# A change to a kernel

A Trainium2 kernel in Tile for eight cores. Each change is traced through the code before it is run; then its result is given, and at the end why.

## The inputs

From the reference program:

~~~python
kernel_name = 'mk_seq_preln_d2_jaxref_r4_616591'
~~~

The reference program's inputs, by name, type and shape, before any split over the cores:

~~~text
L0_attn_x: bfloat16 [4, 512, 1024]
L0_ffn_W_base: bfloat16 [1024, 1024]
L0_ffn_b_base: bfloat16 [1024]
L0_ffn_W_gate: bfloat16 [8, 1024]
L0_ffn_A: bfloat16 [8, 16, 1024]
L0_ffn_B: bfloat16 [8, 1024, 16]
L1_attn_wq_a: bfloat16 [256, 1024]
L1_attn_q_a_ln_w: bfloat16 [256]
L1_attn_wq_b: bfloat16 [4096, 256]
L1_attn_wkv_a: bfloat16 [128, 1024]
L1_attn_kv_a_ln_w: bfloat16 [64]
L1_attn_wkv_b: bfloat16 [6144, 64]
L1_attn_wo: bfloat16 [1024, 4096]
L1_ffn_W: bfloat16 [1024, 1024]
L1_ffn_b: bfloat16 [1024]
L1_ffn_A: bfloat16 [8, 16, 1024]
L1_ffn_B: bfloat16 [8, 1024, 16]
L1_ffn_router_W: bfloat16 [8, 1024]
L1_ffn_router_b: bfloat16 [8]
~~~

## The kernel

This version passes the check below. Parts that the changes do not touch are left out, as marked.

~~~python
import math
import ml_dtypes
import numpy as np
import concourse.bass as bass
from concourse import mybir
BF = mybir.dt.bfloat16
FH = mybir.dt.float16
F32 = mybir.dt.float32
I32 = mybir.dt.int32
# ... lines 10 to 16 stand in the diff
def input_shard_spec():
    return {
        "L0_ffn_W_base": (W8, None),
        "L0_ffn_W_gate": (None, W8),
        "L0_ffn_A": (None, None, W8),
        "L0_ffn_B": (None, W8, None),
        "L1_attn_wq_a": (None, W8),
        "L1_attn_wkv_a": (None, W8),
        "L1_attn_wq_b": (W8, None),
        "L1_attn_wkv_b": (W8, None),
        "L1_attn_wo": (None, W8),
        "L1_ffn_W": (W8, None),
        "L1_ffn_A": (None, None, W8),
        "L1_ffn_B": (None, W8, None),
        "L1_ffn_router_W": (None, W8),
    }
def _rope_tables():
    dim, base, factor = 64, 10000.0, 128.0
    def corr(r):
        return dim * math.log(2048 / (r * 2 * math.pi)) / (2 * math.log(base))
    low = max(math.floor(corr(32.0)), 0)
    high = min(math.ceil(corr(1.0)), dim - 1)
    hi = high + 0.001 if low == high else float(high)
    ramp = np.clip((np.arange(dim // 2, dtype=np.float32) - low) / (hi - low), 0.0, 1.0)
    keep = 1.0 - ramp
    extra = 1.0 / base ** (np.arange(0, dim, 2, dtype=np.float32) / dim)
    inv = extra / factor * (1.0 - keep) + extra * keep
    fr = np.outer(np.arange(512, dtype=np.float32), inv)
    emb = np.concatenate([fr, fr], -1)
    return np.cos(emb).astype(np.float32), np.sin(emb).astype(np.float32)
def _tables():
# ... lines 48 to 50 left out
    for k, (n, m) in enumerate(pairs):
# ... lines 52 to 64 left out
    m64 = np.zeros((128, 4, 16), np.float32)
    par = np.zeros((128, 128), np.float32)
    for i in range(128):
        h, q = i // 16, i % 16
        m64[i, h // 2, q] = 1.0
        par[i, (h % 2) * 64:(h % 2) * 64 + 64] = 1.0
    ch = np.concatenate([np.eye(128), m64.reshape(128, 64), par], 1).astype(np.float16)
# ... lines 72 to 81 left out
    pf = np.zeros((8, 128, 386), np.float32)
    mk = np.zeros((8, 128, 128), np.float32)
    q = p % 16
    for r in range(8):
        pos = np.tile(8 * np.arange(64) + r, 2)
        pf[r, :64, 0:128] = 1.0
        pf[r, 64:, 0:128] = cos[pos].T
        pf[r, :64, 128:256] = sin[pos].T
        pf[r, 64:, 128:256] = sin[pos].T
        pf[r, :, 256:320] = cos[pos]
        pf[r, :, 320:384] = sin[pos]
        inr = ((pos >= 179) & (pos < 511)).astype(np.float32) / 332.0
        for n2 in range(2):
            pf[r, n2 * 64:(n2 + 1) * 64, 384 + n2] = inr[:64]
        for rk in range(8):
            for ck in range(16):
                bad = (ck > q) | ((ck == q) & (rk > r))
                mk[r, :, rk * 16 + ck] = np.where(bad, 1e30, 0.0)
    return cb, ch, cf, pf, mk.astype(ml_dtypes.bfloat16)
def kernel(tc, ins, outs):
    nc = tc.nc
    out = outs[0]
    pid = nc.partition_id()
    cb_np, ch_np, cf_np, pf_np, mk_np = _tables()
    cb_d, ch_d, cf_d = nc.inline_tensor(cb_np, "tab_cb"), nc.inline_tensor(ch_np, "tab_ch"), nc.inline_tensor(cf_np, "tab_cf")
    pf_d, mk_d = nc.inline_tensor(pf_np, "tab_pf"), nc.inline_tensor(mk_np, "tab_mk")
    V, S, G, T = nc.vector, nc.scalar, nc.gpsimd, nc.tensor
    def bc(ap, shape):
        return ap.to_broadcast(shape)
# ... lines 111 to 121 stand in the diff
        w0 = kp.tile([128, 8, 1288], BF, name="w0")
        qa = kp.tile([128, 8, 448], BF, name="qa")
        wq = kp.tile([128, 8, 2, 768], FH, name="wq")
        wov = kp.tile([128, 8, 2, 1024], FH, name="wov")
        w1 = kp.tile([128, 8, 1288], BF, name="w1")
        kall = kp.tile([128, 2, 8, 128], FH, name="kall")
        rall = kp.tile([2, 2, 8, 8], F32, name="rall")
        e16 = kp.tile([128, 8192], BF, name="e16")
        won = e16[:, 0:4096].rearrange("p (b v) -> p b v", b=8)
        woT = e16[:, 4096:8192].rearrange("p (h d) -> p h d", h=4)
        yall = [e16[:].rearrange("p (r d) -> p r d", r=8),
                wq[:].rearrange("p r a f -> p (r a f)")[:, 0:8192].bitcast(BF).rearrange("p (r d) -> p r d", r=8)]
        kp2 = gr[:].bitcast(FH).rearrange("p (t a k) -> p t a k", t=2, a=8)
        oT = w0[:].rearrange("p r f -> p (r f)")[:, 0:4096].bitcast(FH).rearrange("p (t h k) -> p t h k", t=2, h=16)
        cb = kp.tile([128, 960], BF, name="cb")
        ch = kp.tile([128, 320], FH, name="ch")
        cf = kp.tile([128, 162], F32, name="cf")
        pf = kp.tile([128, 386], F32, name="pf")
        mk = kp.tile([128, 128], BF, name="mk")
        x = kp.tile([128, 2, 1024], F32, name="x")
        idb, pmx, selg = cb[:, 0:128], cb[:, 128:320], cb[:, 320:960].rearrange("p (k c) -> p k c", k=10)
        idh, m64, par = ch[:, 0:128], ch[:, 128:192], ch[:, 192:320]
# ... lines 144 to 150 stand in the diff
            for src_, dst_, cst in ((y, z, 3.0), (z, dst, 12.0)):
                V.tensor_tensor(a, v, src_, op=ALU.mult)
                V.tensor_tensor(a, a, src_, op=ALU.mult)
                V.scalar_tensor_tensor(dst_, a, cst, src_, op0=ALU.subtract, op1=ALU.mult)
        with tc.collective(replica_groups=GROUP, sems=13,
                           shared_outs=[t[:] for t in (gr, w0, qa, wq, wov, w1, kall, rall, e16)]) as cc:
            sems = list(cc.sems)
            def bcast(k, dst, src, pat):
                inc = cc.remote_dma_broadcast_einops(dst, src, remote_sem=sems[k], repeat=pat)
                cc.wait_inc(sems[k], inc, acquire=[dst])
            xA = c4(BF, 2048, "xA")[:].rearrange("p (n l) -> p n l", n=4)
            xB = c4(BF, 2048, "xB")[:].rearrange("p (t l) -> p t l", t=2)
            xv = ins["L0_attn_x"].rearrange("b (c r) l -> r c b l", r=8)[bass.ds(pid, 1)].rearrange("o c b l -> (o c) b l")
            for lh in range(2):
                nc.sync.dma_start(out=xA[lh * 64:(lh + 1) * 64], in_=xv[:, :, lh * 512:(lh + 1) * 512])
            nc.scalar.dma_start(out=cf[:], in_=cf_d[:, :])
            nc.scalar.dma_start(out=ch[:], in_=ch_d[:, :])
            nc.scalar.dma_start(out=cb[:], in_=cb_d[:, :])
            n0 = c4(BF, 1664, "n0")
            n1 = c4(BF, 1536, "n1")
            n2_ = c4(BF, 2048, "n2")
            W0n, A0n, B0n, qan, kan = n0[:, 0:1024], n0[:, 1024:1152], n0[:, 1152:1280], n0[:, 1280:1536], n0[:, 1536:1664]
            W1n, A1n, B1n, gn = n1[:, 0:1024], n1[:, 1024:1152], n1[:, 1152:1280], n1[0:8, 1280:1536]
            qbn, qrhs, wvn = n2_[:, 0:1024], n2_[:, 1024:1792], n2_[:, 1792:2048]
            qan, gn = qan.rearrange("p (b d) -> p b d", b=2), gn.rearrange("p (b d) -> p b d", b=2)
            qbn, qrhs, wvn = qbn.rearrange("p (h d) -> p h d", h=4), qrhs.rearrange("p (h d) -> p h d", h=4), wvn.rearrange("p (h d) -> p h d", h=4)
            nc.sync.dma_start(out=W0n, in_=ins["L0_ffn_W_base"][:, :])
            nc.sync.dma_start(out=A0n, in_=ins["L0_ffn_A"].rearrange("e r d -> (e r) d"))
            nc.scalar.dma_start(out=B0n.rearrange("p (e r) -> p e r", e=8), in_=ins["L0_ffn_B"].rearrange("e o r -> o e r"))
# ... lines 180 to 182 left out
            for k in range(2):
                nc.sync.dma_start(out=xB[k * 64:(k + 1) * 64], in_=xvt[:, k])
# ... lines 185 to 187 left out
            G.memset(qrhs, 0.0)
            wkvb = ins["L1_attn_wkv_b"].rearrange("(h p) d -> p h d", p=192)
            nc.sync.dma_start(out=qrhs[0:64, :, 0:64], in_=wkvb[0:64])
            nc.sync.dma_start(out=wvn, in_=wkvb[64:192])
            qw16 = kp.tile([128, 2], BF, name="qw16")
            nc.sync.dma_start(out=qw16[:], in_=ins["L1_attn_q_a_ln_w"].rearrange("(b p) -> p b", p=128))
            nc.sync.dma_start(out=won, in_=ins["L1_attn_wo"].rearrange("(b p) v -> p b v", p=128))
            bia = kp.tile([1, 2, 1024], BF, name="bia")
            nc.sync.dma_start(out=bia[:, 0], in_=ins["L0_ffn_b_base"][:].unsqueeze(0))
            nc.sync.dma_start(out=bia[:, 1], in_=ins["L1_ffn_b"][:].unsqueeze(0))
            nc.sync.dma_start(out=pf[:], in_=pf_d[bass.ds(pid, 1)].rearrange("o p f -> (o p) f"))
            nc.sync.dma_start(out=mk[:], in_=mk_d[bass.ds(pid, 1)].rearrange("o p f -> (o p) f"))
            kw16 = kp.tile([128, 64], BF, name="kw16")
            nc.sync.dma_start(out=kw16[:], in_=ins["L1_attn_kv_a_ln_w"][:].unsqueeze(0).to_broadcast([128, 64]))
            rb16 = kp.tile([2, 8], BF, name="rb16")
            nc.sync.dma_start(out=rb16[:], in_=ins["L1_ffn_router_b"][:].unsqueeze(0).to_broadcast([2, 8]))
# ... lines 204 to 206 left out
            ones = kp.tile([1, 128], BF, name="ones")
            G.memset(ones[:], 1.0)
            warm = kp.tile([1, 1], F32, name="warm")
            G.memset(warm[:], 0.0)
            S.activation(warm[:], warm[:], ACT.Exp)
            st = wk.tile([128, 4, 6], F32, name="st", bufs=1)
            mv = wk.tile([128, 4, 2], F32, name="mv", bufs=1)
            for n in range(4):
                V.bn_stats(st[:, n], xA[:, n])
                V.bn_aggr(mv[:, n], st[:, n])
            me = wk.tile([128, 4, 2], F32, name="me", bufs=1)
            V.tensor_copy(me[:, :, 0], mv[:, :, 0])
            V.tensor_tensor(me[:, :, 1], mv[:, :, 0], mv[:, :, 0], op=ALU.mult)
            V.tensor_tensor(me[:, :, 1], me[:, :, 1], mv[:, :, 1], op=ALU.add)
            pst = ps_o([128, 8])
            T.matmul(pst[:], pairm, me[:].rearrange("p n k -> p (n k)"), start=True, stop=True)
            mr = wk.tile([128, 4, 2], F32, name="mr", bufs=1)
            V.tensor_copy(mr[:], pst[:].rearrange("p (n k) -> p n k", k=2))
            m2 = wk.tile([128, 4], F32, name="m2", bufs=1)
            V.tensor_tensor(m2[:], mr[:, :, 0], mr[:, :, 0], op=ALU.mult)
            V.tensor_tensor(m2[:], mr[:, :, 1], m2[:], op=ALU.subtract)
            rsqrt(mr[:, :, 1], m2[:], 1e-5, 4)
            hA = c4(FH, 2048, "hA")[:].rearrange("p (n l) -> p n l", n=4)
            psg = ps_o([64, 512])
            k = 0
            for n in range(3, -1, -1):
                w = 4 - n
                V.tensor_scalar(hA[:, n], xA[:, n], mr[:, n, 0:1], mr[:, n, 1:2], op0=ALU.subtract, op1=ALU.mult)
                prod = c4(FH, 2048, "prod")[:].rearrange("p (j l) -> p j l", j=4)
                V.tensor_tensor(prod[:, 0:w], bc(hA[:, n:n + 1], [128, w, 512]), hA[:, n:4], op=ALU.mult)
                base = sum(4 - j for j in range(n))
                for j in range(w):
                    T.matmul(psg[:], selg[:, base + j], prod[:, j], start=(k == 0), stop=(k == 9))
                    k += 1
            gs = c4(F32, 1024, "gs")
            S.copy(gs[0:16, 0:512], psg[0:16])
            V.tensor_copy(gs[0:16, 512:1024], psg[32:48])
            bcast(0, gr[:], gs[0:16, :], "R p f -> S (R p) f")
            hT = c4(FH, 2048, "hT")[:].rearrange("p (a j n c) -> p a j n c", a=2, j=4, n=4)
            for j in range(4):
                pt = ps_a([128, 4, 2, 64], FH)
                for n in range(4):
                    T.transpose(pt[:, n].rearrange("p a c -> p (a c)"), hA[:, n, j * 128:(j + 1) * 128], idh)
                S.copy(hT[:, :, j].rearrange("p a n c -> p n a c"), pt[:])
            s1 = c4(BF, 1288, "s1")
            pt = ps_a([128, 1024], BF)
            for b in range(8):
                T.transpose(pt[:, b * 128:(b + 1) * 128], W0n[:, b * 128:(b + 1) * 128], idb)
            S.copy(s1[:, 0:1024], pt[:])
            pt = ps_a([128, 1024], BF)
            T.transpose(pt[:, 0:128], B0n, idb)
            T.transpose(pt[:, 128:256], A0n, idb)
            T.transpose(pt[:, 256:264], gn[:, 0], idb[0:8, 0:8])
            T.transpose(pt[:, 264:272], gn[:, 1], idb[0:8, 0:8])
            V.tensor_copy(s1[:, 1024:1288], pt[:, 0:264])
# ... lines 262 to 268 stand in the diff
            S.copy(s2[:, 0:256], pt[:, 0:256])
            pk = ps_a([128, 192], F32)
            T.matmul(pk[:], kan, pmx, start=True, stop=True)
            V.tensor_copy(s2[:, 256:448], pk[:])
            bcast(2, qa[:], s2[:], "R p f -> S p R f")
            qw = kp.tile([128, 2], F32, name="qw")
            V.tensor_scalar(qw[:], qw16[:], -SM_SCALE, None, op0=ALU.mult)
            s3 = c4(FH, 1536, "s3")[:].rearrange("p (a f) -> p a f", a=2)
# ... lines 277 to 288 stand in the diff
                for pr in range(2):
                    for hh in range(2):
                        h = pr * 2 + hh
                        pt = ps_a([128, 1024], BF)
# ... lines 293 to 304 stand in the diff
                for b in range(8):
                    T.transpose(pt[:, b * 128:(b + 1) * 128], W1n[:, b * 128:(b + 1) * 128], idb)
                S.copy(s5[:, 0:1024], pt[:])
                pt = ps_a([128, 1024], BF)
                T.transpose(pt[:, 0:128], B1n, idb)
                T.transpose(pt[:, 128:256], A1n, idb)
                V.tensor_copy(s5[:, 1024:1280], pt[:, 0:256])
            pg = ps_o([128, 8, 16])
            for b in range(8):
                T.matmul(pg[:, b], gr[:, b * 128:(b + 1) * 128], selr, start=True, stop=True)
            gv = pg[:].rearrange("p b (m n) -> p b n m", m=4)
            mx = wk.tile([128, 8, 4], F32, name="mx", bufs=1)
            V.tensor_reduce(mx[:], gv, axis=AX.X, op=ALU.max)
            e = wk.tile([128, 2, 8, 16], F32, name="e", bufs=1)
            em = lambda k: e[:, k].rearrange("p b (m n) -> p b m n", m=4)
            en = lambda k: e[:, k].rearrange("p b (m n) -> p b n m", m=4)
            V.tensor_tensor(em(0), pg[:].rearrange("p b (m n) -> p b m n", m=4), bc(mx[:].unsqueeze(2), [128, 8, 4, 4]), op=ALU.subtract)
            S.activation(e[:, 0], e[:, 0], ACT.Exp, scale=1.0 / math.sqrt(512.0))
            se = wk.tile([128, 8, 4], F32, name="se", bufs=1)
            V.tensor_reduce(se[:], en(0), axis=AX.X, op=ALU.add)
            V.reciprocal(se[:], se[:])
            V.tensor_tensor(em(1), em(0), bc(se[:].unsqueeze(2), [128, 8, 4, 4]), op=ALU.mult)
            V.tensor_scalar(e[:, 1, :, 0:16:5], e[:, 1, :, 0:16:5], 1.0, None, op0=ALU.add)
            P2 = wk.tile([128, 8, 16, 2], FH, name="P2", bufs=1)
            for d in range(2):
# ... lines 330 to 360 stand in the diff
                S.activation(h_[:, 512:1024], x[:, t, 512:1024], ACT.Identity, scale=mv_[:, 2:3], bias=mv_[:, 3:4])
                V.tensor_scalar(h_[:, 0:512], x[:, t, 0:512], mv_[:, 0:1], mv_[:, 2:3], op0=ALU.subtract, op1=ALU.mult)
                pt_ = ps_a([128, 8, 128], FH)
                for b_ in range(8):
                    T.transpose(pt_[:, b_], h_[:, b_ * 128:(b_ + 1) * 128], idh)
                V.tensor_copy(hT_[:, 0:4], pt_[:, 0:4])
                S.copy(hT_[:, 4:8], pt_[:, 4:8])
                return hT_
            def ffn0(t):
                h1 = layer_norm_T(t)
# ... lines 371 to 377 stand in the diff
                V.tensor_scalar(ge, lg0, m8[:, 1:2], None, op0=ALU.is_ge)
# ... lines 379 to 394 stand in the diff
                pt = ps_a([128, 128], FH)
# ... lines 396 to 418 stand in the diff
                S.activation(nat[:, 128:384], pl[:, 0:256], ACT.Copy, scale=ss[:, 3:4])
                lat = wk.tile([128, 3, 128], FH, name="lat")
                pt = ps_a([128, 3, 128], FH)
                for j in range(3):
                    T.transpose(pt[:, j], nat[:, j * 128:(j + 1) * 128], idh)
                V.tensor_copy(lat[:, 0], pt[:, 0])
                bcast(6 + t, kall[:, t], lat[:, 0], "R p f -> S p R f")
                S.copy(lat[:, 1:3], pt[:, 1:3])
                return lat[:, 1:3]
# ... lines 428 to 451 stand in the diff
                G.memset(ve[:, :, 128:192], 0.0)
                V.tensor_copy(kp2[:, t].rearrange("p a (r c) -> p a r c", r=8), kall[:, t].rearrange("p r (a c) -> p a r c", a=8))
                pv_ = ps_a([128, 8, 64], FH)
                for a in range(8):
# ... lines 456 to 551 stand in the diff
                    bcast(10, yall[0], y[:], "R p f -> S p R f")
                    for n in range(2):
                        nc.sync.dma_start(out=ov[0, n], in_=yall[0][n * 64:(n + 1) * 64])
                else:
                    for half in range(2):
                        hs = slice(half * 512, (half + 1) * 512)
                        bcast(11 + half, yall[1][:, :, hs], y[:, hs], "R p f -> S p R f")
                    for half in range(2):
                        hs = slice(half * 512, (half + 1) * 512)
# ... lines 561 to 589 stand in the diff
~~~

## The check

Each version is built for the chip and then run in the instruction-level simulator with its race detector on. The run must end, and the outputs must be finite and agree with the reference within bounds. A version can fail by a data race, a semaphore race, a deadlock, NaN or inf, wrong values, a read of memory that it has not written, or a refusal by the build. The simulator fills memory that was never written with NaN and refuses most reads of bytes that still belong to an earlier tile. Tile gives a tile its slot at its first write; tiles of one tag take their slots in the order in which the code first writes them, while other ready work may be reordered; a deadlock over slots is found when the kernel is built.

## Change 1, to the kernel above

~~~diff
--- before.py
+++ after.py
@@ -10,7 +10,7 @@
 ACT = mybir.ActivationFunctionType
 ALU = mybir.AluOpType
 AX = mybir.AxisListType
-C4 = 13
+C4 = 11
 GROUP = [list(range(8))]
 SM_SCALE = 128 ** -0.5 * (0.1 * math.log(128.0) + 1.0) ** 2
 W8 = ("core_a", "core_b", "hbm")
@@ -111,11 +111,13 @@
     with tc.sbuf_pool(name="keep", bufs=1) as kp, tc.psum_pool(name="ps", bufs=2) as ps, \
             tc.sbuf_pool(name="wk", bufs=2) as wk:
         def ps_s():
-            return ps.tile([128, 1024], F32, name="s", tag="s")
+            return ps.tile([128, 512], F32, name="s", tag="s", bufs=3)
         def ps_a(shape, dt):
             return ps.tile(shape, dt, name="a", tag="a")
         def ps_o(shape, dt=F32):
-            return ps.tile(shape, dt, name="o", tag="o")
+            return ps.tile(shape, dt, name="o", tag="o", bufs=1)
+        def ps_f(shape, dt=F32):
+            return ps.tile(shape, dt, name="f", tag="f", bufs=2)
         def c4(dt, cols, name):
             return wk.tile([128, cols], dt, name=name, tag="c4", bufs=C4)
         gr = kp.tile([128, 1024], F32, name="gr")
@@ -144,7 +146,7 @@
         selr, pairm, noti, id2 = cf[:, 0:16], cf[:, 16:144], cf[:, 144:160], cf[0:2, 160:162]
         cosq, sinq, cosk, sink, mwt = pf[:, 0:128], pf[:, 128:256], pf[:, 256:320], pf[:, 320:384], pf[:, 384:386]
         def rsqrt(dst, src, eps, k):
-            q_ = wk.tile([128, 4, 4], F32, name="rsq", bufs=3)
+            q_ = wk.tile([128, 4, 4], F32, name="rsq", bufs=6)
             v, y, a, z = (q_[:, j, 0:k] for j in range(4))
             V.tensor_scalar(v, src, eps, 256.0, op0=ALU.add, op1=ALU.mult)
             V.tensor_scalar(y.bitcast(I32), v.bitcast(I32), -0.5, 1597463007.0, op0=ALU.mult, op1=ALU.add)
@@ -262,7 +264,7 @@
             bcast(1, w0[:], s1[:, 0:1288], "R p f -> S p R f")
             s5 = c4(BF, 1288, "s5")
             V.tensor_copy(s5[:, 1280:1288], pt[:, 264:272])
-            s2 = c4(BF, 448, "s2")
+            s2 = wk.tile([128, 448], BF, name="s2", tag="pp", bufs=4)
             pt = ps_a([128, 1024], BF)
             for b in range(2):
                 T.transpose(pt[:, b * 128:(b + 1) * 128], qan[:, b], idb)
@@ -277,12 +279,13 @@
             for h in range(4):
                 G.tensor_copy(qrhs[64:128, h, 64:192], pmx[64:128, 64:192])
             for lb in range(2):
-                pq = ps_s()
+                pq, pr_ = ps_s(), ps_f([128, 256])
                 for h in range(4):
                     lw = qbn[:, h, lb * 128:(lb + 1) * 128]
                     T.matmul(pq[:, h * 128:(h + 1) * 128], lw, qrhs[:, h, 0:128], start=True, stop=True)
-                    T.matmul(pq[:, 512 + h * 64:576 + h * 64], lw, qrhs[:, h, 128:192], start=True, stop=True)
-                S.activation(s3[:, lb], pq[:, 0:768], ACT.Copy, scale=qw[:, lb:lb + 1])
+                    T.matmul(pr_[:, h * 64:64 + h * 64], lw, qrhs[:, h, 128:192], start=True, stop=True)
+                S.activation(s3[:, lb, 0:512], pq[:], ACT.Copy, scale=qw[:, lb:lb + 1])
+                V.tensor_scalar(s3[:, lb, 512:768], pr_[:], qw[:, lb:lb + 1], None, op0=ALU.mult)
             bcast(3, wq[:], s3, "R p a f -> S p R a f")
             def prep_wov():
                 s4 = c4(FH, 2048, "s4")[:].rearrange("p (a f) -> p a f", a=2)
@@ -293,12 +296,12 @@
                         for b in range(8):
                             T.transpose(pt[:, b * 128:(b + 1) * 128], won[:, b, h * 128:(h + 1) * 128], idb)
                         (V.tensor_copy if h % 2 else S.copy)(woT[:, h], pt[:])
-                    po = ps_s()
-                    for hh in range(2):
-                        for half in range(2):
-                            T.matmul(po[hh * 64:(hh + 1) * 64, half * 512:(half + 1) * 512], wvn[:, pr * 2 + hh],
+                    for half in range(2):
+                        po = ps_f([128, 512])
+                        for hh in range(2):
+                            T.matmul(po[hh * 64:(hh + 1) * 64, :], wvn[:, pr * 2 + hh],
                                      woT[:, pr * 2 + hh, half * 512:(half + 1) * 512], start=True, stop=True)
-                    S.copy(s4[:, pr], po[:])
+                        S.copy(s4[:, pr, half * 512:(half + 1) * 512], po[:])
                 return s4
             def prep_w1():
                 pt = ps_a([128, 1024], BF)
@@ -330,31 +333,30 @@
                 V.tensor_copy(P2[:, :, :, d], e[:, 1])
             hTv = hT.rearrange("p a j n c -> p (a j) n c")
             for b2 in range(2):
-                pm_ = ps_s()
-                pv = pm_[:].rearrange("p (t b l) -> p t b l", t=2, b=4)
+                pm_ = [ps_s(), ps_s()]
                 for t in range(2):
-                    T.matmul(pm_[:, t * 512:(t + 1) * 512], idb, xB[:, t, b2 * 512:(b2 + 1) * 512], start=True, stop=False, skip_group_check=True)
+                    T.matmul(pm_[t][:], idb, xB[:, t, b2 * 512:(b2 + 1) * 512], start=True, stop=False, skip_group_check=True)
                 for bb in range(4):
                     b = b2 * 4 + bb
-                    tmp = c4(FH, 1024, "tmp")
+                    tmp = wk.tile([128, 1024], FH, name="tmp", tag="pp", bufs=4)
                     V.tensor_tensor(tmp[:].rearrange("p (m n c d) -> p (m n) c d", m=4, n=4, d=2).rearrange("p (m n) c d -> p m n (c d)", m=4).rearrange("p m n (c d) -> p m n c d", d=2),
                                     bc(P2[:, b].rearrange("p (m n) d -> p m n d", m=4).unsqueeze(3), [128, 4, 4, 32, 2]),
                                     bc(hTv[:, b].unsqueeze(2), [128, 4, 4, 64]).rearrange("p m n (c d) -> p m n c d", d=2), op=ALU.mult)
                     tv = tmp[:].rearrange("p (m t k) -> p m t k", m=4, t=2)
                     for t in range(2):
                         for m in range(4):
-                            T.matmul(pv[:, t, bb], tv[:, m, t], idh, start=False, stop=(m == 3), skip_group_check=True)
+                            T.matmul(pm_[t][:, bb * 128:(bb + 1) * 128], tv[:, m, t], idh, start=False, stop=(m == 3), skip_group_check=True)
                 for t in range(2):
-                    S.copy(x[:, t, b2 * 512:(b2 + 1) * 512], pm_[:, t * 512:(t + 1) * 512])
+                    S.copy(x[:, t, b2 * 512:(b2 + 1) * 512], pm_[t][:])
             s4 = prep_wov()
             bcast(4, wov[:], s4, "R p a f -> S p R a f")
             def layer_norm_T(t):
                 lt = c4(FH, 2048, "lnh")
                 h_, hT_ = lt[:, 0:1024], lt[:, 1024:2048].rearrange("p (b k) -> p b k", b=8)
-                s_ = wk.tile([128, 2, 6], F32, name="lnst")
+                s_ = wk.tile([128, 2, 6], F32, name="lnst", bufs=4)
                 for k_ in range(2):
                     V.bn_stats(s_[:, k_], x[:, t, k_ * 512:(k_ + 1) * 512])
-                mv_ = wk.tile([128, 4], F32, name="lnmv")
+                mv_ = wk.tile([128, 4], F32, name="lnmv", bufs=4)
                 V.bn_aggr(mv_[:, 0:2], s_[:])
                 rsqrt(mv_[:, 2:3], mv_[:, 1:2], 1e-5, 1)
                 V.scalar_tensor_tensor(mv_[:, 3:4], mv_[:, 0:1], -1.0, mv_[:, 2:3], op0=ALU.mult, op1=ALU.mult)
@@ -371,7 +373,7 @@
                 pl = ps_a([128, 136], F32)
                 for b in range(8):
                     T.matmul(pl[:], h1[:, b], w0[:, b, 1152:1288], start=(b == 0), stop=(b == 7))
-                lg = wk.tile([128, 4, 8], F32, name="lg")
+                lg = wk.tile([128, 4, 8], F32, name="lg", bufs=4)
                 lg0, m8, ge, rw = (lg[:, j] for j in range(4))
                 V.tensor_copy(lg0, pl[:, 128:136])
                 V.max(m8, lg0)
@@ -379,16 +381,16 @@
                 V.tensor_scalar(lg0, lg0, m8[:, 0:1], None, op0=ALU.subtract)
                 S.activation(lg0, lg0, ACT.Exp)
                 V.tensor_tensor(rw, lg0, ge, op=ALU.mult)
-                sm = wk.tile([128, 1], F32, name="sm")
+                sm = wk.tile([128, 1], F32, name="sm", bufs=4)
                 V.tensor_reduce(sm[:], rw, axis=AX.X, op=ALU.add)
                 V.reciprocal(sm[:], sm[:])
                 V.tensor_scalar(rw, rw, sm[:], None, op0=ALU.mult)
                 tw = wk.tile([128, 2, 128], FH, name="tw")
                 V.tensor_tensor(tw[:, 0].rearrange("p (e r) -> p e r", e=8), pl[:, 0:128].rearrange("p (e r) -> p e r", e=8),
                                 bc(rw.unsqueeze(2), [128, 8, 16]), op=ALU.mult)
-                pf_ = ps_s()
+                pf_ = [ps_s(), ps_s()]
                 for half in range(2):
-                    o_ = pf_[:, half * 512:(half + 1) * 512]
+                    o_ = pf_[half][:]
                     for b in range(8):
                         T.matmul(o_, h1[:, b], w0[:, half * 4:half * 4 + 4, b * 128:(b + 1) * 128], start=(b == 0), stop=False)
                     T.matmul(o_, ones[:], bia[:, 0, half * 512:(half + 1) * 512], start=False, stop=False)
@@ -396,23 +398,23 @@
                 T.transpose(pt[:], tw[:, 0], idh)
                 S.copy(tw[:, 1], pt[:])
                 for half in range(2):
-                    T.matmul(pf_[:, half * 512:(half + 1) * 512], tw[:, 1], w0[:, half * 4:half * 4 + 4, 1024:1152], start=False, stop=True)
+                    T.matmul(pf_[half][:], tw[:, 1], w0[:, half * 4:half * 4 + 4, 1024:1152], start=False, stop=True)
                 for half in range(2):
                     hs = slice(half * 512, (half + 1) * 512)
-                    V.tensor_tensor(x[:, t, hs], pf_[:, hs], x[:, t, hs], op=ALU.add)
+                    V.tensor_tensor(x[:, t, hs], pf_[half][:], x[:, t, hs], op=ALU.add)
             def latents(t):
                 h2 = layer_norm_T(t)
-                pl = ps_o([128, 448])
+                pl = ps_f([128, 448])
                 for b in range(8):
                     T.matmul(pl[:], h2[:, b], qa[:, b], start=(b == 0), stop=(b == 7))
                 ss = wk.tile([128, 4], F32, name="ss")
                 sj = wk.tile([128, 256], FH, name="sj", bufs=1)
                 S.activation(sj[:, 0:64], pl[:, 256:320], ACT.Square, scale=1.0 / 8, accum_out=ss[:, 0:1])
                 S.activation(sj[:], pl[:, 0:256], ACT.Square, scale=1.0 / 16, accum_out=ss[:, 1:2])
-                k1 = wk.tile([128, 2, 64], F32, name="k1")
+                k1 = wk.tile([128, 2, 64], F32, name="k1", bufs=1)
                 V.tensor_tensor(k1[:, 0], pl[:, 320:384], cosk, op=ALU.mult)
                 V.tensor_tensor(k1[:, 1], pl[:, 384:448], sink, op=ALU.mult)
-                nat = wk.tile([128, 384], FH, name="nat")
+                nat = wk.tile([128, 384], FH, name="nat", bufs=1)
                 V.tensor_tensor(nat[:, 64:128], k1[:, 0], k1[:, 1], op=ALU.add)
                 rsqrt(ss[:, 2:4], ss[:, 0:2], 1e-6, 2)
                 V.scalar_tensor_tensor(nat[:, 0:64], pl[:, 256:320], ss[:, 2:3], kw16[:], op0=ALU.mult, op1=ALU.mult)
@@ -428,24 +430,33 @@
             def queries(t, hg, ql):
                 qt = c4(FH, 2048, "qt")
                 q = qt[:, 0:1024].rearrange("p (a h q) -> p h a q", a=8, h=8)
-                for rr in range(2):
-                    R = hg * 2 + rr
-                    pq = ps_s()
+                t2 = qt[:, 1024:1536]
+                v = lambda ap, n: ap.rearrange("p (h a q) -> p h a q", h=n, a=8)
+                b4 = lambda ap, n: bc(ap.rearrange("p (a q) -> p a q", a=8).unsqueeze(1), [128, n, 8, 16])
+                hold = {}
+                def main_pe(rr):
+                    pq = hold[rr] = ps_f([128, 512])
                     for h in range(4):
                         for lb in range(2):
-                            T.matmul(pq[:, h * 128:(h + 1) * 128], wq[:, R, lb, h * 128:(h + 1) * 128], ql[:, lb], start=(lb == 0), stop=(lb == 1))
-                    for k in range(2):
+                            T.matmul(pq[:, h * 128:(h + 1) * 128], wq[:, hg * 2 + rr, lb, h * 128:(h + 1) * 128], ql[:, lb], start=(lb == 0), stop=(lb == 1))
+                def main_v(rr):
+                    V.tensor_tensor(q[:, rr * 4:rr * 4 + 4], v(hold[rr][:], 4), b4(cosq, 4), op=ALU.mult)
+                def rot_pe():
+                    pq = hold[2] = ps_f([128, 512])
+                    for k in range(4):
                         for lb in range(2):
-                            T.matmul(pq[:, 512 + k * 128:640 + k * 128], wq[:, R, lb, 512 + k * 128:640 + k * 128], ql[:, lb], start=(lb == 0), stop=(lb == 1))
-                    v = lambda ap, n: ap.rearrange("p (h a q) -> p h a q", h=n, a=8)
-                    b4 = lambda ap, n: bc(ap.rearrange("p (a q) -> p a q", a=8).unsqueeze(1), [128, n, 8, 16])
-                    V.tensor_tensor(q[:, rr * 4:rr * 4 + 4], v(pq[:, 0:512], 4), b4(cosq, 4), op=ALU.mult)
-                    t2 = qt[:, 1024 + rr * 256:1280 + rr * 256]
-                    V.tensor_tensor(v(t2, 2), v(pq[:, 512:768], 2), b4(sinq, 2), op=ALU.mult)
+                            T.matmul(pq[:, k * 128:(k + 1) * 128], wq[:, hg * 2 + k // 2, lb, 512 + k % 2 * 128:640 + k % 2 * 128], ql[:, lb], start=(lb == 0), stop=(lb == 1))
+                def rot_v():
+                    V.tensor_tensor(v(t2, 4), v(hold[2][:], 4), b4(sinq, 4), op=ALU.mult)
+                def add(rr):
                     for k in range(2):
                         dst = q[64:128, rr * 4 + k:rr * 4 + 4:2]
-                        (G if k else V).tensor_tensor(dst, dst, v(t2[k * 64:(k + 1) * 64], 2), op=ALU.add)
-                return qt[:, 0:1024].rearrange("p (a k) -> p a k", a=8)
+                        (G if k else V).tensor_tensor(dst, dst, v(t2[k * 64:(k + 1) * 64, rr * 256:(rr + 1) * 256], 2), op=ALU.add)
+                chunks = [[lambda: rot_pe()],
+                          [lambda: main_pe(0), lambda: rot_v()],
+                          [lambda: main_pe(1), lambda: main_v(0), lambda: add(0)],
+                          [lambda: main_v(1), lambda: add(1)]]
+                return qt[:, 0:1024].rearrange("p (a k) -> p a k", a=8), chunks
             def values(t):
                 ve = c4(FH, 1536, "veo")[:].rearrange("p (a f) -> p a f", a=8)
                 G.memset(ve[:, :, 0:64], 0.0)
@@ -456,96 +467,143 @@
                     T.transpose(pv_[:, a], kp2[0:64, t, a], idh[0:64, 0:64])
                 V.tensor_copy(ve[:, :, 64:128], pv_[:])
                 return ve
-            cnt = [0]
-            def attend(t, hg, q, ve):
-                po = ps_o([128, 2, 4, 4, 16])
-                rs = wk.tile([128, 2, 4], F32, name="rs", bufs=3)
+            class Unit:
+                pass
+            blocks = [(t, hg) for t in range(2) for hg in range(4)]
+            units = []
+            for t, hg in blocks:
                 for i in range(4):
-                    w = 128 * (i + 1)
-                    sc = ps_s()
-                    sv = sc[:].rearrange("p (n k) -> p n k", n=2)
                     for n in range(2):
-                        T.matmul(sv[:, n, 0:w], q[:, n * 4 + i], kp2[:, t, n * 4:n * 4 + i + 1].rearrange("p a k -> p (a k)"),
-                                 start=True, stop=False, skip_group_check=True)
-                        T.matmul(sv[:, n, w - 128:w], idb, mk[:], start=False, stop=True, skip_group_check=True)
-                    mn = wk.tile([128, 2], F32, name="mn", bufs=3)
-                    V.tensor_reduce(mn[:], sv[:, :, 0:w], axis=AX.X, op=ALU.min)
-                    pp = c4(FH, 2048, "pp")
-                    P = pp[:, 0:1024].rearrange("p (n k) -> p n k", n=2)
-                    PT = pp[:, 1024:2048].rearrange("p (j n k) -> p j n k", j=4, n=2)
-                    for n in range(2):
-                        S.activation(P[:, n, 0:w], sv[:, n, 0:w], ACT.Exp, scale=-1.0, bias=mn[:, n:n + 1], accum_out=rs[:, n, i:i + 1])
-                    pt = ps_a([128, 4, 2, 128], FH)
-                    for j in range(i + 1):
-                        for n in range(2):
-                            T.transpose(pt[:, j, n], P[:, n, j * 128:(j + 1) * 128], idh)
-                    cnt[0] += 1
-                    (S.copy if cnt[0] % 4 == 0 else V.tensor_copy)(PT[:, 0:i + 1], pt[:, 0:i + 1])
-                    pe = PT.rearrange("p j n (h e q) -> p j n e h q", e=2, q=16)
-                    for n in range(2):
-                        for j in range(i + 1):
-                            T.matmul(po[:, n, i], ve[:, n * 4 + j, 64:192], pe[:, j, n, 0], start=(j == 0), stop=False, skip_group_check=True)
-                            T.matmul(po[:, n, i], ve[:, n * 4 + j, 0:128], pe[:, j, n, 1], start=False, stop=(j == i), skip_group_check=True)
-                V.reciprocal(rs[:], rs[:])
-                nb = c4(FH, 2048, "nb")
-                rm = nb[:, 0:512]
-                G.tensor_tensor(rm.rearrange("p (a k) -> p a k", a=8), bc(m64.unsqueeze(1), [128, 8, 64]),
-                                bc(rs[:].rearrange("p n i -> p (n i)").unsqueeze(2), [128, 8, 64]), op=ALU.mult)
-                pn = ps_a([128, 512], F32)
-                T.matmul(pn[:], par, rm, start=True, stop=True)
-                bs = nb[:, 1024:2048].bitcast(F32)
-                S.copy(bs, pn[:])
-                V.tensor_tensor(oT[:, t, hg * 4:hg * 4 + 4].rearrange("p h (a q) -> p a h q", a=8), po[:].rearrange("p n i h q -> p (n i) h q"),
-                                bs.rearrange("p (a h q) -> p a h q", a=8, h=4), op=ALU.mult)
+                        u = Unit()
+                        u.t, u.hg, u.i, u.n, u.w, u.k = t, hg, i, n, 128 * (i + 1), len(units)
+                        units.append(u)
+            Q, VE, PO, RS = {}, {}, {}, {}
+            def st_S(u):
+                u.s = ps_s()
+                T.matmul(u.s[:, 0:u.w], Q[u.t, u.hg][:, u.n * 4 + u.i], kp2[:, u.t, u.n * 4:u.n * 4 + u.i + 1].rearrange("p a k -> p (a k)"),
+                         start=True, stop=False, skip_group_check=True)
+                T.matmul(u.s[:, u.w - 128:u.w], idb, mk[:], start=False, stop=True, skip_group_check=True)
+            def st_M(u):
+                u.mn = wk.tile([128, 1], F32, name="mn", bufs=4)
+                V.tensor_reduce(u.mn[:], u.s[:, 0:u.w], axis=AX.X, op=ALU.min)
+            def st_E(u):
+                if u.i == 0 and u.n == 0:
+                    RS[u.t, u.hg] = wk.tile([128, 2, 4], F32, name="rs", bufs=3)
+                u.pp = wk.tile([128, 2, 512], FH, name="pp", tag="pp", bufs=4)
+                S.activation(u.pp[:, 0, 0:u.w], u.s[:, 0:u.w], ACT.Exp, scale=-1.0, bias=u.mn[:], accum_out=RS[u.t, u.hg][:, u.n, u.i:u.i + 1])
+            def st_X(u):
+                u.pt = ps_a([128, 4, 128], FH)
+                for j in range(u.i + 1):
+                    T.transpose(u.pt[:, j], u.pp[:, 0, j * 128:(j + 1) * 128], idh)
+            def st_C(u):
+                (V.tensor_copy if u.k % 4 == 3 else S.copy)(u.pp[:, 1, 0:u.w], u.pt[:, 0:u.i + 1].rearrange("p j k -> p (j k)"))
+            def st_O(u):
+                if u.i == 0 and u.n == 0:
+                    PO[u.t, u.hg] = ps_o([128, 2, 4, 4, 16])
+                po = PO[u.t, u.hg]
+                pe = u.pp[:, 1].rearrange("p (j h e q) -> p j e h q", j=4, e=2, q=16)
+                for j in range(u.i + 1):
+                    T.matmul(po[:, u.n, u.i], VE[u.t][:, u.n * 4 + j, 64:192], pe[:, j, 0], start=(j == 0), stop=False, skip_group_check=True)
+                    T.matmul(po[:, u.n, u.i], VE[u.t][:, u.n * 4 + j, 0:128], pe[:, j, 1], start=False, stop=(j == u.i), skip_group_check=True)
+            def finish(t, hg):
+                rs, hold = RS[t, hg], {}
+                def a():
+                    nb = hold["nb"] = c4(FH, 2048, "nb")
+                    V.reciprocal(rs[:], rs[:])
+                    G.tensor_tensor(nb[:, 0:512].rearrange("p (a k) -> p a k", a=8), bc(m64.unsqueeze(1), [128, 8, 64]),
+                                    bc(rs[:].rearrange("p n i -> p (n i)").unsqueeze(2), [128, 8, 64]), op=ALU.mult)
+                    S.copy(nb[:, 1024:2048].bitcast(F32), PO[t, hg][:].rearrange("p n i h q -> p (n i h q)"))
+                def b():
+                    pn = hold["pn"] = ps_f([128, 512])
+                    T.matmul(pn[:], par, hold["nb"][:, 0:512], start=True, stop=True)
+                def c():
+                    V.tensor_tensor(oT[:, t, hg * 4:hg * 4 + 4].rearrange("p h (a q) -> p a h q", a=8),
+                                    hold["nb"][:, 1024:2048].bitcast(F32).rearrange("p (a h q) -> p a h q", a=8, h=4),
+                                    hold["pn"][:].rearrange("p (a h q) -> p a h q", a=8, h=4), op=ALU.mult)
+                return a, b, c
             def project(t, p0, p1):
                 for half in range(2):
                     hs = slice(half * 512, (half + 1) * 512)
-                    pw = ps_o([128, 512])
-                    for pr in range(p0, p1):
-                        T.matmul(pw[:], oT[:, t, pr], wov[:, pr // 2, pr % 2, hs], start=(pr == p0), stop=(pr == p1 - 1))
+                    pw = ps_f([128, 512])
+                    for g in range(p0, p1, 4):
+                        for pr in range(g, g + 4):
+                            T.matmul(pw[:], oT[:, t, pr], wov[:, pr // 2, pr % 2, hs], start=(pr == p0), stop=(pr == p1 - 1))
+                        yield
                     V.tensor_tensor(x[:, t, hs], pw[:], x[:, t, hs], op=ALU.add)
-            def ffn1_route(t):
-                h3 = layer_norm_T(t)
-                pl = ps_a([128, 8], F32)
+                    yield
+            def ffn1(t):
+                lt = c4(FH, 2048, "lnh")
+                h_, h3 = lt[:, 0:1024], lt[:, 1024:2048].rearrange("p (b k) -> p b k", b=8)
+                s_ = wk.tile([128, 2, 6], F32, name="lnst", bufs=4)
+                for k_ in range(2):
+                    V.bn_stats(s_[:, k_], x[:, t, k_ * 512:(k_ + 1) * 512])
+                mv_ = wk.tile([128, 4], F32, name="lnmv", bufs=4)
+                V.bn_aggr(mv_[:, 0:2], s_[:])
+                yield
+                rsqrt(mv_[:, 2:3], mv_[:, 1:2], 1e-5, 1)
+                V.scalar_tensor_tensor(mv_[:, 3:4], mv_[:, 0:1], -1.0, mv_[:, 2:3], op0=ALU.mult, op1=ALU.mult)
+                yield
+                S.activation(h_[:, 512:1024], x[:, t, 512:1024], ACT.Identity, scale=mv_[:, 2:3], bias=mv_[:, 3:4])
+                V.tensor_scalar(h_[:, 0:512], x[:, t, 0:512], mv_[:, 0:1], mv_[:, 2:3], op0=ALU.subtract, op1=ALU.mult)
+                yield
+                pt_ = ps_f([128, 8, 128], FH)
+                for b_ in range(8):
+                    T.transpose(pt_[:, b_], h_[:, b_ * 128:(b_ + 1) * 128], idh)
+                yield
+                V.tensor_copy(h3[:, 0:4], pt_[:, 0:4])
+                S.copy(h3[:, 4:8], pt_[:, 4:8])
+                yield
+                pl = ps_f([128, 8])
                 for b in range(8):
                     T.matmul(pl[:], h3[:, b], w1[:, b, 1280:1288], start=(b == 0), stop=(b == 7))
+                yield
                 lg3 = wk.tile([128, 8], F32, name="lg3")
                 V.tensor_copy(lg3[:], pl[:])
-                pr_ = ps_a([2, 8], F32)
+                pr_ = ps_f([2, 8])
                 T.matmul(pr_[:], mwt, lg3[:], start=True, stop=True)
                 rsd = wk.tile([2, 8], F32, name="rsd")
                 V.tensor_copy(rsd[:], pr_[:])
                 bcast(8 + t, rall[:, t], rsd[:], "R p f -> S p R f")
-                return h3
-            def ffn1(t, h3):
-                ptt = ps_a([128, 128], F32)
+                yield
+                ptt = ps_f([128, 128])
                 for b in range(8):
                     T.matmul(ptt[:], w1[:, b, 1152:1280], h3[:, b], start=(b == 0), stop=(b == 7))
+                tS = wk.tile([128, 128], F32, name="tS", bufs=1)
+                S.copy(tS[:], ptt[:])
+                yield
+                oo = []
+                for half in range(2):
+                    o_ = ps_f([128, 512])
+                    oo.append(o_)
+                    T.matmul(o_[:], ones[:], bia[:, 1, half * 512:(half + 1) * 512], start=True, stop=False)
+                    for b in range(8):
+                        T.matmul(o_[:], h3[:, b], w1[:, half * 4:half * 4 + 4, b * 128:(b + 1) * 128], start=False, stop=False)
+                        if b % 4 == 3:
+                            yield
                 rl = wk.tile([2, 10], F32, name="rl")
                 V.tensor_reduce(rl[:, 0:8], rall[:, t].rearrange("p r e -> p e r"), axis=AX.X, op=ALU.add)
                 V.tensor_tensor(rl[:, 0:8], rl[:, 0:8], rb16[:], op=ALU.add)
                 V.tensor_reduce(rl[:, 8:9], rl[:, 0:8], axis=AX.X, op=ALU.max)
                 V.tensor_scalar(rl[:, 0:8], rl[:, 0:8], rl[:, 8:9], None, op0=ALU.subtract)
+                yield
                 S.activation(rl[:, 0:8], rl[:, 0:8], ACT.Exp, accum_out=rl[:, 9:10])
                 V.reciprocal(rl[:, 9:10], rl[:, 9:10])
                 rx = wk.tile([2, 8, 16], F32, name="rx")
                 V.tensor_scalar(rx[:], bc(rl[:, 0:8].unsqueeze(2), [2, 8, 16]), rl[:, 9:10], 2.0, op0=ALU.mult, op1=ALU.mult)
                 prw = ps_a([128, 2], F32)
                 T.matmul(prw[:], rx[:].rearrange("p e r -> p (e r)"), id2, start=True, stop=True)
+                yield
                 rwt = wk.tile([128, 2], F32, name="rwt")
                 V.tensor_copy(rwt[:], prw[:])
                 tT = wk.tile([128, 2, 64], FH, name="tT")
-                V.tensor_tensor(tT[:], ptt[:].rearrange("p (n c) -> p n c", n=2), bc(rwt[:].unsqueeze(2), [128, 2, 64]), op=ALU.mult)
+                V.tensor_tensor(tT[:], tS[:].rearrange("p (n c) -> p n c", n=2), bc(rwt[:].unsqueeze(2), [128, 2, 64]), op=ALU.mult)
+                yield
                 y = c4(BF, 1024, "y")
                 for half in range(2):
                     hs = slice(half * 512, (half + 1) * 512)
-                    o_ = ps_o([128, 512])
-                    for b in range(8):
-                        T.matmul(o_[:], h3[:, b], w1[:, half * 4:half * 4 + 4, b * 128:(b + 1) * 128], start=(b == 0), stop=False)
-                    T.matmul(o_[:], ones[:], bia[:, 1, hs], start=False, stop=False)
-                    T.matmul(o_[:], tT[:].rearrange("p n c -> p (n c)"), w1[:, half * 4:half * 4 + 4, 1024:1152], start=False, stop=True)
-                    V.tensor_tensor(y[:, hs], o_[:], x[:, t, hs], op=ALU.add)
-                return y
+                    T.matmul(oo[half][:], tT[:].rearrange("p n c -> p (n c)"), w1[:, half * 4:half * 4 + 4, 1024:1152], start=False, stop=True)
+                    V.tensor_tensor(y[:, hs], oo[half][:], x[:, t, hs], op=ALU.add)
+                store(t, y)
             ov = out.rearrange("(t n) (c r) d -> t n c r d", n=2, r=8)
             def store(t, y):
                 if t == 0:
@@ -561,29 +619,54 @@
                         for n in range(2):
                             nc.sync.dma_start(out=ov[1, n, :, :, hs], in_=yall[1][n * 64:(n + 1) * 64, :, hs])
             ffn0(0)
-            ql0 = latents(0)
+            ql = [latents(0)]
             ffn0(1)
-            ql1 = latents(1)
+            ql.append(latents(1))
             prep_w1()
             bcast(5, w1[:], s5[:, 0:1288], "R p f -> S p R f")
-            ql = [ql0, ql1]
-            steps = [(t, hg) for t in range(2) for hg in range(4)]
-            q = {(0, 0): queries(0, 0, ql0)}
-            ve = {0: values(0)}
-            for k, (t, hg) in enumerate(steps):
-                if k + 1 < 8:
-                    q[steps[k + 1]] = queries(*steps[k + 1], ql[steps[k + 1][0]])
-                if steps[k] == (0, 2):
-                    ve[1] = values(1)
-                attend(t, hg, q[(t, hg)], ve[t])
-                if steps[k] == (1, 0):
-                    project(0, 0, 16)
-                    h30 = ffn1_route(0)
-                if steps[k] == (1, 1):
-                    y0 = ffn1(0, h30)
-                    store(0, y0)
-                if steps[k] == (1, 2):
-                    project(1, 0, 12)
-            project(1, 12, 16)
-            h31 = ffn1_route(1)
-            store(1, ffn1(1, h31))
+            ET = mybir.EngineType
+            with tc.manual_schedule(engines={ET.PE, ET.Activation, ET.DVE, ET.Pool}):
+                Q[0, 0], ch_ = queries(0, 0, ql[0])
+                for c_ in ch_:
+                    for f in c_:
+                        f()
+                VE[0] = values(0)
+                work = {k: [] for k in range(80)}
+                for b, (t, hg) in enumerate(blocks[1:]):
+                    nxt, ch_ = None, None
+                    def start(t=t, hg=hg, b=b):
+                        Q[t, hg], ch2 = queries(t, hg, ql[t])
+                        for j, c_ in enumerate(ch2):
+                            work[b * 8 + 2 + j] += c_
+                    work[b * 8 + 1].append(start)
+                work[20].append(lambda: VE.__setitem__(1, values(1)))
+                def chain():
+                    yield from project(0, 0, 16)
+                    yield from ffn1(0)
+                gen = chain()
+                for k in range(34, 64):
+                    work[k].append(lambda: next(gen, None))
+                for k in range(-2, 64 + 4):
+                    if 0 <= k + 2 < 64:
+                        st_S(units[k + 2])
+                        st_M(units[k + 2])
+                    if 0 <= k + 1 < 64:
+                        st_E(units[k + 1])
+                    if 0 <= k < 64:
+                        st_X(units[k])
+                        st_C(units[k])
+                    if 0 <= k - 1 < 64:
+                        st_O(units[k - 1])
+                        if (k - 1) % 8 == 7:
+                            a, b, c = finish(*blocks[(k - 1) // 8])
+                            a()
+                            work[k + 1].append(b)
+                            work[k + 2].append(c)
+                    for f in work.get(k, []):
+                        f()
+                for _ in gen:
+                    pass
+                for _ in project(1, 0, 16):
+                    pass
+                for _ in ffn1(1):
+                    pass
~~~

### Trace

1. Hunks in order.
 - `C4` goes 13→11.
 - PSUM tags become `s` [128,512] F32 bufs=3, `a` bufs=2 (unchanged), `o` bufs=1, and a new `f` bufs=2.
 - `rsq` bufs 3→6.
 - `s2` moves from `c4` to a new tag `pp` (bufs=4).
 - The wq prep splits `pq` into `pq` (`s`) and `pr_` (`f`).
 - The wov prep uses two `f` tiles per pair.
 - The mixing stage uses two `s` tiles, and `tmp` moves to `pp`.
 - `lnst`, `lnmv`, `lg` and `sm` get bufs=4; `pf_` becomes two `s` tiles.
 - `latents` uses `f`; `k1` and `nat` get bufs=1.
 - `queries` returns chunks, each using `f`.
 - `attend` becomes the stages S, M, E, X, C, O plus `finish`.
 - `project` and `ffn1` become generators using `f`.
 - The driver becomes a `work` table run under `tc.manual_schedule(engines={PE, Activation, DVE, Pool})`.

2. PSUM space. A bank is 2 KiB per partition and there are eight. `s` 3×2048 B, `a` 2×2048 B (`[128,1024] BF` or `[128,8,64] FH` at most one bank), `o` 1, `f` 2×2048 B (`[128,8,128] FH` = 2048 B). The sum is 3+2+1+2 = 8 banks, so it fits exactly.

3. SBUF space. `c4` gives back 2×4096 = 8192 B and `pp` takes 4×2048 = 8192 B. `tS` adds 512 B; `k1` (−512) and `nat` (−768) return more than the small tiles add (rsq +192, lg +256, the others about 290). There is no net growth.

4. `c4` with 11 slots in the prologue. First writes run xA, n0, n1, xB, n2, hA, four prod, gs: eleven. Then hT needs a slot; the first `prod` is free after its selg matmuls, which depend on nothing later. At s4 the live ones are xB, n1, n2, hT, s5, s3, s4 and perhaps gs, s1, n0: ten. No cycle here.

5. Mixing stage. `pm_ = [ps_s(), ps_s()]` fits in three `s` slots. Each bank opens with one `start=True` over all 512 columns, then the transposing matmuls accumulate with `start=False`. The Trainium skill states that a first matmul clears the bits of its whole bank; here that happens once per bank before any accumulation, so the sums stand.

6. Stage pipeline. At trip k the order is S(k+2), M(k+2), E(k+1), X(k), C(k), O(k-1), then `work[k]`.
 - `s`: s(k+1) and s(k+2) are live, s(k) was read by E at the previous trip. Two or three slots suffice.
 - `pp`: pp(k-1), pp(k), pp(k+1) live, four slots.
 - `a`: pt(k) dies at C(k); `prw` of `ffn1` may span one trip, and two slots hold both.
 - `o`: PO is last read by the `S.copy` in `a()`, traced at k=8m+8, before the next block's first O at k=8m+9.
 - `rs`: allocated at E of a block's first unit, and `finish` reads it after all eight columns were written by `accum_out`.

7. Operand checks. `c()` multiplies SBUF `nb` by PSUM `pn`: one PSUM input. `G.tensor_tensor` in `a()` and `add` reads only SBUF. The add to q columns `rr*4+k` on partitions 64:128 takes `t2` half k; `rot_v` writes all 512 columns of t2 first. For `rr=1`, columns 256:512 hold `wq[:, hg*2+1]`, because `k // 2` is 1 for k=2,3. Values agree.

8. The `f` tag, first with queries alone. For b=0: `rot_pe` at k=2, `main_pe(0)` then `rot_v` at k=3, `main_pe(1)` then `main_v(0)` at k=4. Two are live at once. That fits.

9. `f` with the generator. `next(gen)` runs at k=34 to 63. `project` yields after each of four groups and after the add: k=34–38 for half 0, 39–43 for half 1. At k=35 `pw` and the rotated tile are live when `main_pe(0)` needs a third. Is that a lock? The rotated tile is released by `rot_v` on the vector queue, which needs only `rot_pe`, already ahead on the tensor queue. So `main_pe(0)` only waits. The same holds at k=36, where `main_v(0)` frees a slot.

10. `ffn1(0)` steps: statistics k=44, rsqrt 45, normalise 46, transposes 47, copies 48, `pl` 49, `lg3`/`pr_`/broadcast 50, `ptt`/`tS` 51. At k=49 `pl` is joined by `pn` of the block finished at k=48. At k=50 `pr_` takes `pl`'s slot after the `lg3` copy, and `c` frees `pn` before `rot_pe`. At k=51 `ptt` is freed by `S.copy(tS[:], ptt[:])`, which depends on earlier tensor work only. No lock so far.

11. Next, the two output tiles. `o_ = ps_f([128, 512])` for half 0 is first written at k=52 (second yield at 53); half 1 at k=54 (yield at 55). Both are kept in `oo`. The reads that release them are `V.tensor_tensor(y[:, hs], oo[half][:], ...)`, each after `T.matmul(oo[half][:], tT..., stop=True)`. The yields between are `rl` at 56, `prw` at 57, `tT` at 58, so those final matmuls are traced at k=59. From k=54 to k=59 both `f` slots are held.

12. Does any other `f` tile fall in that window? Queries for the last block (b=6) start at k=49 and end with `main_v(1)` at k=53, so none from there. `finish` is called when `(k - 1) % 8 == 7`: k=56 is one such trip (55 % 8 = 7, block 6). It does `work[k + 1].append(b)`, hence at k=57 `pn = ps_f([128, 512])` with `T.matmul(pn[:], par, ...)`.

13. Can that matmul get a slot? It needs oo[0] or oo[1] released. Release of oo[0] needs the vector add of k=59, which needs the tensor-engine matmul with `tT` of k=59. With PE under `manual_schedule`, tensor instructions keep the traced order, and the `pn` matmul of k=57 stands ahead of the `tT` matmul of k=59. The vector queue has the same shape: `c()` at k=58 reads `pn` and stands ahead of the add into `y` at k=59. The cycle closes: pn matmul → slot of oo → add into y → tT matmul → pn matmul. Unlike step 9, the releasing work sits behind the waiter on its own engine.

14. Recheck of the count: if the generator were two calls earlier the window would miss k=57. Ten `project` calls (34–43), eight `ffn1` calls to `tS` (44–51), four for `oo` (52–55), then 56, 57, 58, 59. The count stands. `work[57]` also runs the generator's `prw` step first, which does not release `oo`.

15. Remaining places. After the loop, `b` and `c` of block 7 were traced at k=65 and 66, before `project(1)`; `ffn1(1)` then runs alone with two `oo` tiles. No further lock.

16. Weighing. The arithmetic, space and operand checks close; the slot cycle on tag `f` at k=57 is fixed by the traced order and does not depend on timing. The one assumption is that `manual_schedule` keeps PE's order, as its name and its engine list say. The forecast is a deadlock over PSUM slots, most likely found when the kernel is built.

Verdict before the run: it deadlocks (chance of passing: 10 in 100).

### Result

The version deadlocked.

~~~text
concourse.bass_interp.DeadlockException: Deadlock detected!
Tile f_2252 (needed by I-2253, InstMatmult from kernel.py::518) is waiting for a slot of tag 'f' (without tag= or offset=, a tile's tag is its name) of pool 'ps' (bufs=2); all of that tag's slots are held by f_2112, f_2174.
If the tiles on a line above must be live at the same time, raise bufs= for their tag or give some of them another tag.
Core 0, ins I-2255, InstMatmult from kernel.py::483 deadlocked waiting for instruction I-2253, InstMatmult from kernel.py::518 to start in instruction I-2255
Core 0, ins I-2256, InstMatmult from kernel.py::485 deadlocked waiting for instruction I-2255, InstMatmult from kernel.py::483 to start in instruction I-2256
Core 0, ins I-2258, InstTensorReduce from kernel.py::488 deadlocked waiting for instruction I-2255, InstMatmult from kernel.py::483 to complete in instruction I-2258
Core 0, ins I-2258, InstTensorReduce from kernel.py::488 deadlocked waiting for instruction I-2256, InstMatmult from kernel.py::485 to complete in instruction I-2258
Core 0, ins I-2262, InstMatmult from kernel.py::497 deadlocked waiting for instruction I-2256, InstMatmult from kernel.py::485 to start in instruction I-2262
Core 0, ins I-2263, InstMatmult from kernel.py::497 deadlocked waiting for instruction I-2262, InstMatmult from kernel.py::497 to start in instruction I-2263
Core 0, ins I-2264, InstTensorCopy from kernel.py::499 deadlocked waiting for instruction I-2263, InstMatmult from kernel.py::497 to complete in instruction I-2264
Core 0, ins I-2264, InstTensorCopy from kernel.py::499 deadlocked waiting for instruction I-2262, InstMatmult from kernel.py::497 to complete in instruction I-2264
Core 0, ins I-2265, InstMatmult from kernel.py::506 deadlocked waiting for instruction I-2263, InstMatmult from kernel.py::497 to start in instruction I-2265
Core 0, ins I-2266, InstMatmult from kernel.py::507 deadlocked waiting for instruction I-2265, InstM
~~~

## Trying a fix

Steps 11 to 13 already found this: f_2252, first written by I-2253 at line 518, is the `pn` tile of `finish`, and f_2112 and f_2174 are the two `oo` tiles. The repair must keep `pn` out of the `f` slots; `ps_a` gives it a bank of tag `a`, within eight banks.

~~~diff
--- before.py
+++ after.py
@@ -515,5 +515,5 @@
                     S.copy(nb[:, 1024:2048].bitcast(F32), PO[t, hg][:].rearrange("p n i h q -> p (n i h q)"))
                 def b():
-                    pn = hold["pn"] = ps_f([128, 512])
+                    pn = hold["pn"] = ps_a([128, 512], F32)
                     T.matmul(pn[:], par, hold["nb"][:, 0:512], start=True, stop=True)
                 def c():
~~~

From k=54 to k=59 no third `f` tile is traced, so the cycle is gone, and PSUM stays at eight banks. The new risk is tag `a`: at k=57 `prw` and `pn` take both slots, so X(58) waits. The `rwt` copy frees `prw` behind only M(60) on the vector queue, and C(58) is on the scalar engine, so nothing closes a cycle. A fault hidden behind k=57, in the tail or in values, remains possible. Chance of passing: 83 in 100.

The patched version passed the check.

The pass confirms that taking `pn` off tag `f` cures the fault for the check, and that no later deadlock shows; the patched version was not run on a chip. It names no ordering by hand; the only new waits are those for the slots of tag `a`. Taking `pn` off tag `f` is not the only repair, as the try's "must" suggests: tracing `b` and `c` of block 6 after the `y` step of k=59 would open the same cycle, but that was not run. The patch gives up the separation of `pn` from the transposes: near k=58 `pn`, `prw` and the `pt` tiles share the two slots of `a`, so a transpose can wait where it did not before. The rest of change 1 stays.

## Why change 1 failed

The rule that decides the case is that `tc.manual_schedule` keeps the tensor engine's traced order, so a matmul that waits for a slot also holds back every matmul traced after it. The chain of matmuls in the message, each waiting for the one before "to start", shows that order. Before change 1 `pn` came from `ps_a`, and `ffn1` added each output tile into `y` within its own half, so no output tile was held across other work.

On a chip. The build stops while the instructions are being ordered, so no program exists and nothing reaches a chip.

The trace in hindsight. Steps 11 to 13 decided it, and they hold: both `f` slots taken from k=54 to k=59, `pn` due at k=57, and the releasing matmul behind it on the tensor engine. Steps 13 and 16 assumed that `manual_schedule` keeps PE's order, and the message settles that. The patched version bears out the waits of step 9, and those of step 10 in which `pn` has no part, as harmless: it keeps `f` at two slots, and the slots there are released from the vector or scalar queue by work that needs nothing behind the waiter.

To carry over. When engine orders are fixed, list for each tag which tiles are still held where another tile of the tag is first written. Where they fill every slot, check that at least one of them can be released without any instruction that waits for that first write, be it through its engine's order or through its data.
